# A change to a kernel

A Trainium2 kernel in raw Bass. Each change is traced through the code before it is run; then its result is given, and at the end why.

## The inputs

From the reference program:

~~~python
kernel_name = 'mk_recurrent_d2_jaxref_r8_ea5fa5'
~~~

The reference program's inputs, by name, type and shape:

~~~text
L0_attn_x: float32 [2, 512, 512]
L0_ffn_gate_w: float32 [512, 8]
L0_ffn_up_w: float32 [512, 1024]
L0_ffn_down_w: float32 [1024, 512]
L0_ffn_fc1_w: float32 [512, 256]
L0_ffn_fc2_w: float32 [256, 512]
L0_ffn_expert_w: float32 [256, 256]
L0_ffn_ln_gamma: float32 [512]
L0_ffn_ln_beta: float32 [512]
L1_attn_norm_w: float32 [512]
L1_attn_in_proj_w: float32 [18560, 512]
L1_attn_conv_w: float32 [10240, 4]
L1_attn_conv_b: float32 [10240]
L1_attn_dt_bias: float32 [128]
L1_attn_A_log: float32 [128]
L1_attn_Dp: float32 [128]
L1_attn_gnorm_w: float32 [8192]
L1_attn_out_proj_w: float32 [512, 8192]
L1_ffn_gate_q: int32 [1792, 512]
L1_ffn_gate_s: float32 [1792, 4]
L1_ffn_up_q: int32 [1792, 512]
L1_ffn_up_s: float32 [1792, 4]
L1_ffn_down_q: int32 [512, 1792]
L1_ffn_down_s: float32 [512, 14]
~~~

## The kernel

This version passes the check below. Parts that the changes do not touch are left out, as marked.

~~~python
from contextlib import ExitStack
import concourse.bass as bass
from concourse import mybir
F32 = mybir.dt.float32
U32 = mybir.dt.uint32
I32 = mybir.dt.int32
F32R = mybir.dt.float32r
ALU = mybir.AluOpType
ACT = mybir.ActivationFunctionType
P = 128
T = 1024
NT = T // P
D = 512
KD = D // P
NB = 2
SEQ = T // NB
TB = SEQ // P
TOPK = 6
EPS = 1e-5
UP = 1024
KU = UP // P
LAT = 256
KL = LAT // P
NE = 8
HEADS = 128
HP = 64
GROUPS = 8
NST = 128
HG = HEADS // GROUPS
CG = HG * HP
KC = CG // P
DI = HEADS * HP
CONV = 4
INT = 1792
KI = INT // P
GU = 2 * KD * P
TURN_STEP = 6
GROUP_N = 3 * NT * HG + 4 * HG
class Sems:
    def __init__(self, nc, ctx):
        self.nc, self.ctx = nc, ctx
    def __call__(self, name):
        return self.ctx.enter_context(self.nc.semaphore(name))
def chain_on(eng, sem):
    n = [0]
    def link(ins):
        n[0] += 1
        ins.then_inc(sem, 1)
        eng.wait_ge(sem, n[0])
    return link
def three_passes(nc, dst, l_hi, l_lo, r_hi, r_lo, start, stop):
    nc.tensor.matmul(dst, l_hi, r_hi, start=start, stop=False)
    nc.tensor.matmul(dst, l_hi, r_lo, start=False, stop=False)
    return nc.tensor.matmul(dst, l_lo, r_hi, start=False, stop=stop)
def layer0(nc, a, x1, x1_mv, ident, x1_dram, x1_stored, table):
    with ExitStack() as ctx:
        sem = Sems(nc, ctx)
        def sb(name, shape, dt=F32):
            return ctx.enter_context(nc.sbuf_tensor(name, shape, dt))
# ... lines 60 to 95 left out
        at = sb("at", [P, NT, 8], U32)
# ... lines 97 to 102 left out
        ps_a = ctx.enter_context(nc.psum_tensor("ps_a", [P, 4, 512], F32))
        ps_d = ctx.enter_context(nc.psum_tensor("ps_d", [P, 4, 512], F32))
# ... lines 105 to 135 left out
        A_N, D_N = 2 * KD + KU + 2 * KL, 3 * TB
        def a_dft(n, m): return NT + A_N * n + m
        def a_up(n, m): return NT + A_N * n + KD + m
        def a_lat(n, m): return NT + A_N * n + KD + KU + m
        def a_exo(n, m): return NT + A_N * n + KD + KU + KL + m
        def a_rout(n, t): return NT + A_N * n + KD + KU + 2 * KL + t
        def d_corr(n, t): return D_N * n + t
        def d_log(n, t): return D_N * n + TB + t
        def d_shared(n, t): return D_N * n + 2 * TB + t
# ... lines 145 to 173 left out
            def turn(eng_sem, i, base=4):
                if i >= base:
                    pe.wait_ge(eng_sem, i - base + 1)
# ... lines 177 to 253 left out
        def up_hi(act, k):
            nc.scalar.activation(upw_hi[:, k, :], upw[:, k, :], ACT.Copy).then_inc(up_hi_ready, 1)
        @block.scalar
        def _(act):
# ... lines 258 to 269 left out
            for n in range(NB):
# ... lines 271 to 283 left out
                for m in range(KU):
                    i = a_up(n, m)
                    act.wait_ge(pe_a, i + 1)
                    if n:
                        act.wait_ge(pe_d, d_shared(n - 1, TB - 1) + 1)
                    nc.scalar.activation(hid[:, m, :], ps_a[:, i % 4, :], ACT.Relu).then_inc(act_took, 1)
                for m in range(KL):
                    i = a_lat(n, m)
# ... lines 292 to 302 left out
                for t in range(TB + 2):
                    g = n * TB + t
                    if t < TB:
# ... lines 306 to 310 left out
                        nc.scalar.activation(routed[:, t % 2, :], ps_a[:, i % 4, :], ACT.Copy,
                                             scale=rsum[:, g:g + 1]).then_inc(act_took, 1)
                    if t >= 2:
                        act.wait_ge(affine_ready, g - 1)
# ... lines 315 to 319 left out
        def _(dve):
            link = chain_on(dve, dve_chain)
            def xn_rest(t):
                c = slice(t * P, (t + 1) * P)
                dve.wait_ge(act_took, t + 1)
                nc.vector.tensor_tensor(xnT_lo[:, :, c], ps_a[:, t % 4, :].rearrange("p (k c) -> p k c", k=KD),
                                        xnT_hi[:, :, c].bitcast(F32), ALU.subtract).then_inc(xn_lo_ready, 1)
            for t in range(NT):
                dve.wait_ge(x_loaded[t], 16)
                link(nc.vector.bn_stats(stats[:, t, :], x1[:, t, :]))
                link(nc.vector.bn_aggr(mv[:, t, :], stats[:, t, :]))
                nc.vector.tensor_scalar(mv[:, t, 1:2], mv[:, t, 1:2], EPS, None, ALU.add).then_inc(var_ready, 1)
            dve.wait_ge(std_ready, 1)
            link(nc.vector.reciprocal(rstd[:], std[:]))
# ... lines 334 to 430 left out
def layer1_inputs(nc, a, xn, mv, x1_stored, ident, ones, h_hi, h_lo, group_dram, acs_dram, g_dram):
    with ExitStack() as ctx:
        sem = Sems(nc, ctx)
        def sb(name, shape, dt=F32):
            return ctx.enter_context(nc.sbuf_tensor(name, shape, dt))
# ... lines 436 to 469 left out
        ps = ctx.enter_context(nc.psum_tensor("m_ps", [P, 8, 512], F32))
# ... lines 471 to 500 left out
        group_ready = sem("m_group_ready")
# ... lines 502 to 515 left out
        def g_store(sp, j):
            sp.wait_ge(g_ready, j + 1)
            sp.dma_start(g_dram[:, j, :], g[:, j % 4, :]).then_inc(g_stored[j % 4], 16)
        def pe_gate_up(pe, m):
            pe.wait_ge(gu_lo_ready, m + 1)
            for n in range(NB):
                if m:
                    pe.wait_ge(inner_ready[n], m)
                for part in range(2):
                    for k in range(KD):
                        at = slice((part * KD + k) * P, (part * KD + k + 1) * P)
                        c = slice(n * SEQ, (n + 1) * SEQ)
                        mm = three_passes(nc, ps[:, 2 * n + part, :], gu_hi[:, m % 2, at], gu_lo[:, m % 2, at],
                                          xn_hi[:, k, c], xn_lo[:, k, c], k == 0, k == KD - 1)
                mm.then_inc(gate_up_done[n], 1)
# ... lines 531 to 544 left out
        def pe_turn(src, first):
            for t in range(NT):
                mm = nc.tensor.transpose(ps[:, first + t // 4, (t % 4) * P:(t % 4 + 1) * P],
                                         src[:, t * P:(t + 1) * P], ident[:])
            mm.then_inc(turned, 1)
        def act_gate_up(act, m):
            act.wait_ge(gu_scaled, m + 1)
            if m >= 2:
                act.wait_ge(gate_up_done[NB - 1], m - 1)
            nc.scalar.activation(gu_hi[:, m % 2, :], gu_w[:, m % 2, :], ACT.Copy).then_inc(gu_hi_ready, 1)
        def act_down(act, i):
            act.wait_ge(d_scaled, i + 1)
            if i >= 2:
                act.wait_ge(down_done, i - 1)
            nc.scalar.activation(d_hi[:, i % 2, :], d_w[:, i % 3, :], ACT.Copy).then_inc(d_hi_ready, 1)
        def act_in(act, i):
            n = i // KI
            act.wait_ge(inner_ready[n], i % KI + 1)
            if i >= 2:
                act.wait_ge(down_done, i - 1)
            nc.scalar.activation(in_hi[:, i % 2, :], gated[:, 0, :] if n == 0 else inner1[:, i % KI, :],
                                 ACT.Copy).then_inc(in_hi_ready, 1)
        def act_out(act, j):
            act.wait_ge(down_done, KI * (j // TB + 1))
            if j >= 4:
                act.wait_ge(g_stored[j % 4], 16 * (j // 4))
            bank = j + 4 if j < TB else j - TB
            nc.scalar.activation(g[:, j % 4, :], ps[:, bank, :], ACT.Silu).then_inc(g_ready, 1)
        def act_exp(act, n):
            act.wait_ge(v_ready, n + 1)
            if n:
                act.wait_ge(acs_ready, n * TB)
            nc.scalar.activation(av, v[:, n, :], ACT.Abs).then_inc(act_chain, 1)
            act.wait_ge(act_chain, n + 1)
            nc.scalar.activation(e, av, ACT.Exp, scale=-1.0).then_inc(e_ready, 1)
        def act_decay(act, n):
            for t in range(n * TB, (n + 1) * TB):
                act.wait_ge(acs_ready, t + 1)
                last = acs[:, (t + 1) * P - 1:(t + 1) * P]
                ins = nc.scalar.activation(decay[:, t * P:(t + 1) * P], acs[:, t * P:(t + 1) * P], ACT.Exp,
                                           bias=last, scale=-1.0)
            ins.then_inc(decay_ready, 1)
            for i, t in enumerate((n * TB + 1, n * TB + 2)):
                ins = nc.scalar.activation(lastdecay[:, 2 * n + i:2 * n + i + 1],
                                           acs[:, (t + 1) * P - 1:(t + 1) * P], ACT.Exp)
            ins.then_inc(decay_ready, 1)
        def dve_log_terms(link, n):
            dve = nc.vector
            dve.wait_ge(e_ready, n + 1)
            dve.tensor_scalar(u1, e, 1.0, None, ALU.add).then_inc(u1_ready, 1)
            dve.wait_ge(u1_ready, n + 1)
            link(dve.tensor_scalar(av, u1, -1.0, None, ALU.add))
            link(dve.tensor_scalar(z, av, 0.0, None, ALU.is_equal))
            link(dve.tensor_tensor(av, av, z, ALU.add))
            link(dve.reciprocal(step, av))
            link(dve.tensor_tensor(step, step, e, ALU.mult))
            link(dve.tensor_tensor(z, z, e, ALU.mult))
        def dve_dt(link, n):
# ... lines 603 to 611 left out
            for t in range(TB):
                at = slice((n * TB + t) * P, (n * TB + t + 1) * P)
                dve.tensor_tensor_scan(acs[:, at], ones[:], step[:, t * P:(t + 1) * P], 0.0, ALU.mult,
                                       ALU.add).then_inc(acs_ready, 1)
        def dve_decay(n):
            dve, c = nc.vector, slice(n * SEQ, (n + 1) * SEQ)
            dve.wait_ge(decay_ready, 2 * (n + 1))
            dve.tensor_tensor(decay[:, c], decay[:, c], dt[:, c], ALU.mult).then_inc(dd_ready, 1)
            for i in (2 * n, 2 * n + 1):
                dve.tensor_scalar(diag[:, i, :], ident[:], lastdecay[:, i:i + 1], None,
                                  ALU.mult).then_inc(diag_ready, 1)
        def dve_group():
            def banks(b):
                return ps[:, b:b + 2, :].rearrange("p b (t g h) -> p (b t) g h", t=4, g=GROUPS)
            def part(i):
                return group[:, :, i * NT * HG:(i + 1) * NT * HG].rearrange("p g (t h) -> p t g h", t=NT)
            dve = nc.vector
            for i, (at, bank) in enumerate(((0, 0), (2, 2), (1, 0))):
                dve.wait_ge(turned, i + 1)
                dve.tensor_copy(part(at), banks(bank)).then_inc(group_ready, 1)
            dve.wait_ge(turned, 4)
            dve.tensor_copy(group[:, :, 3 * NT * HG:].rearrange("p g (c h) -> p c g h", c=4),
                            ps[:, 2, :].rearrange("p (c g h) -> p c g h", c=4, g=GROUPS)).then_inc(group_ready, 1)
        def dve_in_lo(dve, i):
            dve.wait_ge(in_hi_ready, i + 1)
            nc.vector.tensor_tensor(in_lo[:, i % 2, :], gated[:, 0, :] if i < KI else inner1[:, i % KI, :],
                                    in_hi[:, i % 2, :].bitcast(F32), ALU.subtract).then_inc(in_lo_ready, 1)
        def dve_scale_gate_up(dve, m):
            dve.wait_ge(gu_loaded[m % 2], 32 * (m // 2 + 1))
            nc.vector.tensor_tensor(gu_w[:, m % 2, :], gu_q[:, m % 2, :], gu_w[:, m % 2, :],
                                    ALU.mult).then_inc(gu_scaled, 1)
        def dve_scale_down(dve, i):
            dve.wait_ge(d_loaded[i % 3], 32 * (i // 3 + 1))
            nc.vector.tensor_tensor(d_w[:, i % 3, :], d_q[:, i % 3, :], d_w[:, i % 3, :],
                                    ALU.mult).then_inc(d_scaled, 1)
        def dve_turned(dve, t):
            if t < NT:
                if t >= 2:
                    dve.wait_ge(h_turned, t - 1)
                dve.wait_ge(xn_ready, t + 1)
                nc.vector.tensor_scalar(h[:, t % 2, :], xn[:, t, :], rrms[:, t:t + 1], None,
                                        ALU.mult).then_inc(h_ready, 1)
                c = slice(t * P, (t + 1) * P)
                dve.wait_ge(xn_hi_ready, t + 1)
                nc.vector.tensor_tensor(xn_lo[:, :, c], ps[:, t % 2, :].rearrange("p (k c) -> p k c", k=KD),
# ... lines 657 to 668 left out
        def _(sp):
            def load_gate_up(m):
                if m >= 2:
                    sp.wait_ge(gu_lo_ready, m - 1)
                sp.dma_start(gu_q[:, m % 2, :], a["gu_q"][m]).then_inc(gu_loaded[m % 2], 16)
                sp.dma_start(gu_w[:, m % 2, :], a["gu_s"][m:m + 1, :].to_broadcast((P, GU))
                             ).then_inc(gu_loaded[m % 2], 16)
            def load_down(i):
                if i >= 3:
                    sp.wait_ge(d_lo_ready, i - 2)
                m = i % KI
                sp.dma_start(d_q[:, i % 3, :], a["d_q"][m]).then_inc(d_loaded[i % 3], 16)
                sp.dma_start(d_w[:, i % 3, :], a["d_s"][m:m + 1, :].to_broadcast((P, D))
                             ).then_inc(d_loaded[i % 3], 16)
# ... lines 683 to 686 left out
            for m in range(KI):
# ... lines 688 to 692 left out
                if m == TURN_STEP + 2:
                    sp.wait_ge(group_ready, 4)
                    sp.dma_start(group_dram, group[:]).then_inc(stored, 16)
            for i in range(KI, 2 * KI):
# ... lines 697 to 705 left out
        def _(pe):
# ... lines 707 to 735 left out
            for m in range(1, KI):
                if m == TURN_STEP:
# ... lines 738 to 743 left out
                    pe.wait_ge(dd_ready, NB)
                    pe.wait_ge(group_ready, 1)
                    pe_turn(decay, 0)
                    pe.wait_ge(diag_ready, 4)
                    pe.wait_ge(group_ready, 2)
                    mm = nc.tensor.matmul(ps[:, 2, :], ones[:], diag[:].rearrange("p c h -> p (c h)"),
                                          start=True, stop=True)
                    mm.then_inc(turned, 1)
                    pe_down(pe, m - 1)
                    pe.wait_ge(group_ready, 4)
                    pe_gate_up(pe, m)
                    continue
# ... lines 756 to 760 left out
        def _(act):
# ... lines 762 to 781 left out
            act.wait_ge(loaded, 64)
            nc.scalar.activation(aexp[:], alog[:], ACT.Exp).then_inc(aexp_ready, 1)
            for m in range(KI):
                if m and m + 1 < KI:
# ... lines 786 to 810 left out
        def _(dve):
            link = chain_on(dve, dve_chain)
            nc.vector.tensor_scalar(var_eps[:], mv[:, :, 1], EPS, None, ALU.add).then_inc(var_ready, 1)
            dve.wait_ge(std_ready, 1)
            link(nc.vector.reciprocal(rstd[:], std[:]))
# ... lines 816 to 820 left out
            link(nc.vector.tensor_tensor(meansq[:], meansq[:], mv[:, :, 1], ALU.mult))
            nc.vector.tensor_scalar(meansq[:], meansq[:], EPS, None, ALU.add).then_inc(meansq_ready, 1)
            for t in range(2, NT):
                nc.vector.tensor_scalar(xn[:, t, :], xn[:, t, :], mv[:, t, 0:1], rstd[:, t:t + 1],
# ... lines 825 to 865 left out
            def rest_gate_up(m):
                pool.wait_ge(gu_hi_ready, m + 1)
                nc.gpsimd.tensor_tensor(gu_lo[:, m % 2, :], gu_w[:, m % 2, :], gu_hi[:, m % 2, :].bitcast(F32),
                                        ALU.subtract).then_inc(gu_lo_ready, 1)
            def rest_down(i):
                pool.wait_ge(d_hi_ready, i + 1)
                nc.gpsimd.tensor_tensor(d_lo[:, i % 2, :], d_w[:, i % 3, :], d_hi[:, i % 2, :].bitcast(F32),
                                        ALU.subtract).then_inc(d_lo_ready, 1)
# ... lines 874 to 889 left out
BC_SLOT = 2
LOADS = [("HG", k) for k in range(BC_SLOT)] + [("BC", 0)] + [("HG", k) for k in range(BC_SLOT, KC)]
NLOAD = len(LOADS)
CONVS = [2 + k for k in range(BC_SLOT)] + [0, 1] + [2 + k for k in range(BC_SLOT, KC)]
NCONV = len(CONVS)
def slot_jobs(k):
    def ahead(i):
        return i // KC, i % KC
    jobs = [("ST", *ahead(k + 1)), ("DIAG", 0, k), ("OFF", 0, k), ("T", *ahead(k + 2))]
    if k == BC_SLOT:
        jobs += [("H", 1, CONVS.index(0)), ("H", 1, CONVS.index(1))]
    if k == 5:
        jobs += [("CB", 1, 0), ("BT", 1, 0)]
    return jobs + [("G", 1, k), ("H", 1, CONVS.index(2 + k))]
JOBS = [job for k in range(KC) for job in slot_jobs(k)]
PER = {"ST": KC, "DIAG": KC, "OFF": KC, "H": NCONV, "T": KC, "G": KC, "CB": 1, "BT": 1}
BANKS = 4
assert len(JOBS) % BANKS == 0
def mixer(nc, a, acc, ident, ones, h_hi, h_lo, group_dram, acs_dram, x1_dram, g_dram, out):
    with ExitStack() as ctx:
        sem = Sems(nc, ctx)
        def sb(name, shape, dt=F32):
            return ctx.enter_context(nc.sbuf_tensor(name, shape, dt))
        mask = sb("s_mask", [P, P])
        par = sb("s_par", [P, 2, 66])
        steps = sb("s_steps", [P, 2, 3, TB, HG])
# ... lines 916 to 931 left out
        cbt = sb("s_cbt", [P, 2, TB, P])
# ... lines 933 to 935 left out
        rows = sb("s_rows", [P, 4, SEQ])
        lm = sb("s_lm", [P, 4, SEQ])
        scale = sb("s_scale", [P, 2, 3 * P])
# ... lines 939 to 947 left out
        ps = ctx.enter_context(nc.psum_tensor("s_ps", [P, BANKS, 512], F32))
        ps_o = ctx.enter_context(nc.psum_tensor("s_ps_o", [P, TB, 512], F32))
# ... lines 950 to 956 left out
        ssq_done = sem("s_ssq_done")
        ssq_took = sem("s_ssq_took")
        op_done = sem("s_op_done")
        op_took = sem("s_op_took")
        w_hi_ready = sem("s_w_hi_ready")
        w_lo_ready = sem("s_w_lo_ready")
        wo_hi_ready = sem("s_wo_hi_ready")
        wo_lo_ready = sem("s_wo_lo_ready")
        skip_ready = sem("s_skip_ready")
        tap_ready = sem("s_tap_ready")
        conv_chain = sem("s_conv_chain")
        th_ready = sem("s_th_ready")
        tile_ready = sem("s_tile_ready")
        tg_ready = sem("s_tg_ready")
        state_chain = sem("s_state_chain")
        diff_ready = sem("s_diff_ready")
        exp_ready = sem("s_exp_ready")
        scale_ready = sem("s_scale_ready")
        m_ready = sem("s_m_ready")
        pool_chain = sem("s_pool_chain")
        y_ready = sem("s_y_ready")
        y_hi_ready = sem("s_y_hi_ready")
        y_lo_ready = sem("s_y_lo_ready")
        sq_ready = sem("s_sq_ready")
        ssq_ready = sem("s_ssq_ready")
        rms_ready = sem("s_rms_ready")
        rrms_ready = sem("s_rrms_ready")
        back = [sem(f"s_back{n}") for n in range(NB)]
        product_ready = sem("s_product_ready")
        out_ready = sem("s_out_ready")
        out_stored = sem("s_out_stored")
        class Unit:
            def __init__(self, g, b, first=False, last=False):
                self.g, self.b, self.u, self.first, self.last = g, b, 2 * g + b, first, last
                self.scans = not (isinstance(g, int) and g < 0)
            def ahead(self, n):
                if n == 1:
                    return Unit(self.g + self.b, 1 - self.b, first=not self.scans)
                return self if n == 0 else Unit(self.g - 1 + self.b, 1 - self.b)
            def at(self, per, i):
                return self.u * per + i + 1
        def exists(un, job):
            return not un.last if job[1] else un.scans
        def bank_free(pe, un, job):
            pos, owner = JOBS.index(job) - BANKS, un
# ... lines 1002 to 1012 left out
        def before(un):
            return Unit(-1, 1) if un.first else un.ahead(-1)
        def bank(job):
            return ps[:, JOBS.index(job) % BANKS, :]
        def load_slot(v, c):
            return (v.b + c) % 2, NLOAD * v.g + (NLOAD * v.b + c) // 2 + 1
        def loads_of(k):
            return [c for c in range(NLOAD) if LOADS[c] == ("HG", k) or k == BC_SLOT and LOADS[c][0] == "BC"]
        def loads_at_start(k):
            return loads_of(k) if k == 0 else [LOADS.index(("HG", k))] if k == BC_SLOT else []
        def loads_ahead(k):
            return [c for c in loads_of(k + 1) if c not in loads_at_start(k + 1)] if k + 1 < KC else []
        def conv_tile(v, i):
            j = CONVS[i]
            return bT[:, v.b, :] if j == 0 else cT[:, v.b, :] if j == 1 else hid[:, j - 2, :]
        def channel_tile_before(un, k):
            if not (un.scans if k == 0 else not un.last):
                return None
            i = CONVS.index(2 + (k - 1) % KC)
            return un.ahead(1 if k else 0), i, bank(("H", 1, i))
        UNITS = NB * GROUPS
        x1_b = w_raw[:].rearrange("p b (h d) -> p (b h) d", d=D)
        def ffn_b(t):
            return (cv if t % TB < 2 else th)[:, t % 2, :]
        def sp_back(sp, n):
            if n == 0:
                sp.wait_ge(w_lo_ready, UNITS * NLOAD)
            else:
                sp.wait_ge(out_ready, TB)
            sp.dma_start(x1_b, x1_dram[:, n * TB:(n + 1) * TB, :]).then_inc(back[n], 16)
            if n == 0:
                sp.wait_ge(tile_ready, UNITS * NCONV)
            sp.dma_start(cv[:], g_dram[:, n * TB:n * TB + 2, :]).then_inc(back[n], 16)
            sp.dma_start(th[:], g_dram[:, n * TB + 2:(n + 1) * TB, :]).then_inc(back[n], 16)
        def product(eng, tensor_tensor, t):
            eng.wait_ge(op_took, (UNITS - NB + t // TB) * TB + t % TB + 1)
            eng.wait_ge(back[t // TB], 48)
            tensor_tensor(acc[:, t, :], acc[:, t, :], ffn_b(t), ALU.mult).then_inc(product_ready, 1)
        def dve_total(dve, t):
            dve.wait_ge(product_ready, t + 1)
            dve.wait_ge(back[t // TB], 48)
            nc.vector.tensor_tensor(acc[:, t, :], acc[:, t, :], x1_b[:, t % TB, :], ALU.add).then_inc(out_ready, 1)
        def sp_out(sp, tiles):
            for t in tiles:
                sp.wait_ge(out_ready, t + 1)
                sp.dma_start(out[:, t, :], acc[:, t, :]).then_inc(out_stored, 16)
        def sp_params(sp, v, wait):
            if wait is not None:
                sp.wait_ge(y_hi_ready, wait)
                sp.wait_ge(y_lo_ready, wait)
            sp.dma_start(par[:, v.b], a["par"][:, bass.ds(v.g, 1), :].rearrange("p g c -> p (g c)")
                         ).then_inc(par_loaded[v.b], 16)
            src = group_dram[:, bass.ds(v.g, 1), 0:3 * NT * HG].rearrange("p g (s t h) -> p (g s) (t h)", s=3, t=NT)
            sp.dma_start(steps[:, v.b].rearrange("p s t h -> p s (t h)"),
                         src[:, :, v.b * TB * HG:(v.b + 1) * TB * HG]).then_inc(par_loaded[v.b], 16)
            at = 3 * NT * HG + v.b * 2 * HG
            sp.dma_start(cdecay[:, v.b].rearrange("p c h -> p (c h)"),
                         group_dram[:, bass.ds(v.g, 1), at:at + 2 * HG].rearrange("p g c -> p (g c)")
                         ).then_inc(par_loaded[v.b], 16)
        def sp_load(sp, v, c, free=True):
            slot, _ = load_slot(v, c)
            if free:
                sp.wait_ge(w_lo_ready, v.u * NLOAD + c - 1)
            sp.dma_start(w_raw[:, slot, :], a["w_in"][bass.ds(v.g * NLOAD + c, 1), :, :].rearrange("o p n -> (o p) n")
                         ).then_inc(w_loaded[slot], 16)
        def sp_rows(sp, v, k, free=True):
            for h in (2 * k, 2 * k + 1):
                if free:
                    sp.wait_ge(diff_ready, v.u * HG + h - 3)
                    sp.wait_ge(scale_ready, v.u * HG + h - 3)
                sp.dma_start(rows[:, h % 4, :], acs_dram[bass.ds(v.g * HG + h, 1), v.b * SEQ:(v.b + 1) * SEQ]
                             .to_broadcast((P, SEQ))).then_inc(rows_loaded[h % 4], 16)
        def sp_unit(sp, un):
            v = un.ahead(1)
            if not un.scans:
                sp.dma_start(mask[:], a["mask"]).then_inc(mask_loaded, 16)
            for k in range(KC):
                if un.scans:
                    if not (un.first and k < 2):
                        sp.wait_ge(wo_lo_ready, un.u * KC + k - 1)
                    sp.dma_start(wo_raw[:, k % 2, :], a["w_out"][bass.ds(un.g * KC + k, 1), :, :]
                                 .rearrange("o p n -> (o p) n")).then_inc(wo_loaded[k % 2], 16)
                job = ("T", *divmod(k + 2, KC))
                if exists(un, job):
                    sp_rows(sp, un.ahead(job[1]), job[2], free=un.scans)
                if not un.last:
                    for c in loads_of(k):
                        sp_load(sp, v, c, free=un.scans or c >= 2)
                    if k == 0:
                        sp_params(sp, v, None if un.first or not un.scans else un.u * KC)
                elif k == 1:
                    sp_back(sp, 0)
        def sp_last(sp):
            sp_out(sp, range(TB))
            sp_back(sp, 1)
            sp_out(sp, range(TB, NT))
            sp.wait_ge(out_stored, 16 * NT)
        def pe_project(pe, v, c, half, dst, kind):
            slot, _ = load_slot(v, c)
            pe.wait_ge(w_hi_ready, v.at(NLOAD, c))
            pe.wait_ge(w_lo_ready, v.at(NLOAD, c))
            cols = slice(v.b * SEQ, (v.b + 1) * SEQ)
            for k in range(KD):
                at = slice((half * KD + k) * P, (half * KD + k + 1) * P)
                mm = three_passes(nc, dst, w_hi[:, slot, at], w_lo[:, slot, at], h_hi[:, k, cols], h_lo[:, k, cols],
                                  k == 0, k == KD - 1)
            mm.then_inc(done[kind], 1)
        def pe_cb(pe, v, dst):
            pe.wait_ge(tile_ready, v.at(NCONV, CONVS.index(1)))
            for i in range(TB):
                c = slice(i * P, (i + 1) * P)
                mm = nc.tensor.matmul(dst[:, c], bT[:, v.b, c], cT[:, v.b, c], start=True, stop=True)
            mm.then_inc(done["CB"], 1)
        def pe_bt(pe, v, dst):
            for i in range(TB - 1):
                c = slice(i * P, (i + 1) * P)
                mm = nc.tensor.transpose(dst[:, c], bT[:, v.b, c], ident[:])
            mm.then_inc(done["BT"], 1)
        def pe_turn(pe, v, k, dst):
            pe.wait_ge(tile_ready, v.at(NCONV, CONVS.index(2 + k)))
            for i in range(TB):
                c = slice(i * P, (i + 1) * P)
                mm = nc.tensor.transpose(dst[:, c], hid[:, k, c], ident[:])
            mm.then_inc(done["T"], 1)
        def pe_state(pe, v, k, dst):
            pe.wait_ge(took["BT"], v.at(1, 0))
            pe.wait_ge(took["T"], v.at(KC, k))
            for i in range(TB - 1):
                mm = nc.tensor.matmul(dst[:, i * P:(i + 1) * P], b_l[:, v.b, i, :], hdd[:, k % 2, i, :],
                                      start=True, stop=True)
            mm.then_inc(done["ST"], 1)
        def pe_op(pe, v, k, tiles):
            if tiles[0] == 0:
                for s in (wo_hi_ready, wo_lo_ready, y_hi_ready, y_lo_ready):
                    pe.wait_ge(s, v.at(KC, k))
            for t in tiles:
                c = slice(t * P, (t + 1) * P)
                mm = three_passes(nc, ps_o[:, t, :], y_hi[:, k % 2, c], y_lo[:, k % 2, c], wo_hi[:, k % 2, :],
                                  wo_lo[:, k % 2, :], k == 0, k == KC - 1)
            if tiles[-1] == TB - 1:
                mm.then_inc(op_done, 1)
        def pe_ssq(pe, v, dst):
            pe.wait_ge(ssq_ready, v.at(KC - 1, KC - 2))
            for t in range(TB):
                mm = nc.tensor.matmul(dst[:, 3 * P + t:3 * P + t + 1], ssq[:, t * P:(t + 1) * P], ones[:, 0:1], start=True, stop=True)
            mm.then_inc(ssq_done, 1)
        def pe_unit(pe, un):
            prev = before(un)
            for k in range(KC):
                done_pair = (un, k - 1) if k else (prev, KC - 1)
                for job in slot_jobs(k):
                    kind, n, i = job
                    if exists(un, job):
                        v = un.ahead(n)
                        dst = bank(job)
                        bank_free(pe, un, job)
                        if kind == "CB":
                            pe_cb(pe, v, dst)
                        elif kind == "BT":
                            pe_bt(pe, v, dst)
                        elif kind == "ST":
                            pe_state(pe, v, i, dst)
                        elif kind == "T":
                            pe_turn(pe, v, i, dst)
                        elif kind == "H":
                            j = CONVS[i]
                            c, half = (LOADS.index(("BC", 0)), j) if j < 2 else (LOADS.index(("HG", j - 2)), 0)
                            pe_project(pe, v, c, half, dst, "H")
                        elif kind == "G":
                            pe_project(pe, v, LOADS.index(("HG", i)), 1, dst, "G")
                        elif kind == "DIAG":
                            pe.wait_ge(m_ready, v.at(HG, 2 * k + 1))
                            pe.wait_ge(took["T"], v.at(KC, k))
                            for e in range(2):
                                for j in range(TB):
                                    c = slice(j * P, (j + 1) * P)
                                    mm = nc.tensor.matmul(dst[e * HP:(e + 1) * HP, c],
                                                          hdt[:, k % 2, j, e * HP:(e + 1) * HP],
                                                          lm[:, (2 * k + e) % 4, c], start=True, stop=True)
                            mm.then_inc(done["DIAG"], 1)
                        else:
                            if k == 0 and not un.first:
                                pe_ssq(pe, prev, dst)
                            pe.wait_ge(took["ST"], v.at(KC, k))
                            for j in range(TB - 1):
                                mm = nc.tensor.matmul(dst[:, j * P:(j + 1) * P], state[:, k % 2, j, :],
                                                      cT[:, un.b, (j + 1) * P:(j + 2) * P], start=True, stop=True)
                            mm.then_inc(done["OFF"], 1)
                    if done_pair[0].scans and kind in ("DIAG", "OFF"):
                        if kind == "DIAG" and done_pair[1] == 0 and not un.first:
                            pe.wait_ge(op_took, un.u * TB)
                        pe_op(pe, *done_pair, (0, 1) if kind == "DIAG" else (2, 3))
        def pe_last(pe):
            v = Unit(GROUPS - 1, 1)
            pe_op(pe, v, KC - 1, (0, 1))
            pe_op(pe, v, KC - 1, (2, 3))
            pe.wait_ge(took["OFF"], v.at(KC, KC - 1))
            pe_ssq(pe, v, ps[:, 0, :])
        def act_w(act, v, c, first=False):
            slot, n = load_slot(v, c)
            act.wait_ge(w_loaded[slot], 16 * n)
            if not (first and c < 2):
                act_done(act, v, c - 2)
            nc.scalar.activation(w_hi[:, slot, :], w_raw[:, slot, :], ACT.Copy).then_inc(w_hi_ready, 1)
        def act_done(eng, v, c):
            u = v.u if c >= 0 else v.u - 1
            kind, k = LOADS[c % NLOAD]
            eng.wait_ge(done["H"], u * NCONV + CONVS.index(1 if kind == "BC" else 2 + k) + 1)
        def act_diff(act, v, k, first=False):
            if not first:
                act.wait_ge(done["DIAG"], v.u * KC + k - 1)
            for h in (2 * k, 2 * k + 1):
                act.wait_ge(rows_loaded[h % 4], 16 * (v.u * (HG // 4) + h // 4 + 1))
                for i in range(TB):
                    c = slice(i * P, (i + 1) * P)
                    ins = nc.scalar.activation(lm[:, h % 4, c], rows[:, h % 4, c], ACT.Relu,
                                               bias=steps[:, v.b, 2, i, h:h + 1], scale=-1.0)
                ins.then_inc(diff_ready, 1)
        def act_exps(act, v, k):
            for h in (2 * k, 2 * k + 1):
                act.wait_ge(diff_ready, v.at(HG, h))
                nc.scalar.activation(lm[:, h % 4, :], lm[:, h % 4, :], ACT.Exp, scale=-1.0).then_inc(exp_ready, 1)
        def act_scale(act, v, k, first=False):
            if not first:
                act.wait_ge(took["OFF"], v.u * KC + k - 1)
            for h in (2 * k, 2 * k + 1):
                e = h % 2
                nc.scalar.activation(scale[e * HP:(e + 1) * HP, k % 2, :], rows[e * HP:(e + 1) * HP, h % 4, P:],
                                     ACT.Exp).then_inc(scale_ready, 1)
        def act_tap(act, v, i, src):
            j = CONVS[i]
            act.wait_ge(done["H"], v.at(NCONV, i))
            act.wait_ge(par_loaded[v.b], 48 * (v.g + 1))
            if not v.first or i >= 2:
                act.wait_ge(tile_ready, v.u * NCONV + i - 1)
            nc.scalar.activation(cv[:, i % 2, :], src, ACT.Identity,
                                 bias=par[:, v.b, 40 + j:41 + j],
                                 scale=par[:, v.b, 4 * j + 3:4 * j + 4]).then_inc(tap_ready, 1)
        def act_tanh(act, v, i):
            act.wait_ge(took["H"], v.at(NCONV, i))
            nc.scalar.activation(th[:, i % 2, :], cv[:, i % 2, :], ACT.Tanh, scale=0.5).then_inc(th_ready, 1)
        def act_gate(act, v, k, src):
            act.wait_ge(done["G"], v.at(KC, k))
            if not v.first or k:
                act.wait_ge(took["G"], v.u * KC + k)
            nc.scalar.activation(tg[:], src, ACT.Tanh, scale=0.5).then_inc(tg_ready, 1)
        def act_y(act, un, k):
            act.wait_ge(y_ready, un.at(KC, k))
            if not (un.first and k < 2):
                act.wait_ge(op_done, un.u * KC + k - 1)
            nc.scalar.activation(y_hi[:, k % 2, :], ysum[:, k % 2, :], ACT.Copy,
                                 scale=par[:, un.b, 58 + k:59 + k]).then_inc(y_hi_ready, 1)
        def act_sq(act, un, k):
            if k >= 2:
                act.wait_ge(ssq_ready, un.u * (KC - 1) + max(k - 2, 1))
            elif not un.first:
                act.wait_ge(ssq_ready, un.u * (KC - 1))
            nc.scalar.activation(sq[:, k % 2, :], ysum[:, k % 2, :], ACT.Square).then_inc(sq_ready, 1)
        def act_wo(act, un, k):
            act.wait_ge(wo_loaded[k % 2], 16 * (un.u * (KC // 2) + k // 2 + 1))
            if not (un.first and k < 2):
                act.wait_ge(op_done, un.u * KC + k - 1)
            nc.scalar.activation(wo_hi[:, k % 2, :], wo_raw[:, k % 2, :], ACT.Copy).then_inc(wo_hi_ready, 1)
        def act_rms(act, v):
            act.wait_ge(ssq_took, v.at(1, 0))
            nc.scalar.activation(rms[:], meansq[:], ACT.Sqrt).then_inc(rms_ready, 1)
        def act_unit(act, un):
            v = un.ahead(1)
            b_at, c_at = CONVS.index(0), CONVS.index(1)
            for k in range(KC):
                tile = channel_tile_before(un, k)
                job = ("T", *divmod(k + 2, KC))
                two_on = (un.ahead(job[1]), job[2]) if exists(un, job) else None
                b_and_c = k == BC_SLOT and not un.last
                if tile:
                    act_tap(act, *tile)
                if not un.last:
                    for c in loads_at_start(k):
                        act_w(act, v, c, not un.scans)
                if not un.scans and not b_and_c:
                    for c in loads_ahead(k):
                        act_w(act, v, c, not un.scans)
                if two_on:
                    act_diff(act, *two_on, not un.scans)
                if tile:
                    act_tanh(act, *tile[:2])
                if k == 0 and un.scans and not un.first:
                    act_rms(act, un.ahead(-1))
                if two_on:
                    act_exps(act, *two_on)
                    act_scale(act, *two_on, not un.scans)
                if b_and_c:
                    act_tap(act, v, b_at, bank(("H", 1, b_at)))
                if un.scans:
                    act_wo(act, un, k)
                if k == 0 and not un.last:
                    act_gate(act, v, k, bank(("G", 1, k)))
                if un.scans and not un.last and not b_and_c:
                    for c in loads_ahead(k):
                        act_w(act, v, c, not un.scans)
                if un.scans:
                    act_y(act, un, k)
                if b_and_c:
                    act_tap(act, v, c_at, bank(("H", 1, c_at)))
                    act_tanh(act, v, b_at)
                if k and not un.last:
                    act_gate(act, v, k, bank(("G", 1, k)))
                if b_and_c:
                    for c in loads_ahead(k):
                        act_w(act, v, c, not un.scans)
                    act_tanh(act, v, c_at)
                if un.scans:
                    act_sq(act, un, k)
        def dve_state(dve, v, k, src, c):
# ... lines 1327 to 1333 left out
            for e in range(2):
                h, cols = 2 * k + e, slice(e * HP, (e + 1) * HP)
                ins = nc.vector.scalar_tensor_tensor(
                    state[:, k % 2, c, cols], state[:, k % 2, c - 1, cols], cdecay[:, v.b, c - 1, h:h + 1],
                    src[:, c * P + e * HP:c * P + (e + 1) * HP], ALU.mult, ALU.add)
            ins.then_inc(state_chain if c == 1 else took["ST"], 1)
        def dve_turn(dve, v, k, src):
            dve.wait_ge(done["T"], v.at(KC, k))
            pair = slice(2 * k, 2 * k + 2)
            by_head = src.rearrange("p (c h e) -> p c h e", c=TB, h=2)
            nc.vector.tensor_tensor(hdd[:, k % 2].rearrange("p c (h e) -> p c h e", h=2), by_head[:, 0:TB - 1],
                                    steps[:, v.b, 1, 0:TB - 1, pair].unsqueeze(3).to_broadcast((P, TB - 1, 2, HP)),
                                    ALU.mult)
            nc.vector.tensor_tensor(hdt[:, k % 2].rearrange("p c (h e) -> p c h e", h=2), by_head,
                                    steps[:, v.b, 0, :, pair].unsqueeze(3).to_broadcast((P, TB, 2, HP)),
                                    ALU.mult).then_inc(took["T"], 1)
        def dve_m(dve, v, h):
            dve.wait_ge(exp_ready, v.at(HG, h))
            nc.vector.tensor_tensor(lm[:, h % 4, :], lm[:, h % 4, :], cbt[:, v.b].rearrange("p c i -> p (c i)"),
                                    ALU.mult).then_inc(m_ready, 1)
        def dve_conv(dve, v, i, src, d):
            j = CONVS[i]
            if d == 1:
                dve.wait_ge(tap_ready, v.at(NCONV, i))
            else:
                dve.wait_ge(conv_chain, (v.u * NCONV + i) * 2 + d - 1)
            dst = cv[:, i % 2, d:]
            nc.vector.scalar_tensor_tensor(dst, src[:, 0:SEQ - d], par[:, v.b, 4 * j + 3 - d:4 * j + 4 - d],
                                           dst, ALU.mult, ALU.add).then_inc(conv_chain if d < 3 else took["H"], 1)
        def dve_silu(dve, v, i):
            dve.wait_ge(th_ready, v.at(NCONV, i))
            nc.vector.scalar_tensor_tensor(conv_tile(v, i), th[:, i % 2, :], 1.0, cv[:, i % 2, :], ALU.add,
                                           ALU.mult).then_inc(tile_ready, 1)
        def dve_gate(dve, v, k, src):
            dve.wait_ge(tg_ready, v.at(KC, k))
            if not v.first:
                dve.wait_ge(y_ready, (v.u - 1) * KC + k + 1)
            nc.vector.scalar_tensor_tensor(gate[:, k, :], tg[:], 1.0, src, ALU.add, ALU.mult).then_inc(took["G"], 1)
        def dve_cb(dve, v, src):
            dve.wait_ge(done["CB"], v.at(1, 0))
            nc.vector.tensor_tensor(cbt[:, v.b], src.rearrange("p (c i) -> p c i", c=TB),
                                    mask[:].unsqueeze(1).to_broadcast((P, TB, P)), ALU.mult).then_inc(took["CB"], 1)
        def dve_bt(dve, v, src):
            dve.wait_ge(done["BT"], v.at(1, 0))
            nc.vector.tensor_copy(b_l[:, v.b].rearrange("p c n -> p (c n)"), src[:, 0:3 * P]).then_inc(took["BT"], 1)
        def dve_skip(dve, v):
            dve.wait_ge(par_loaded[v.b], 48 * (v.g + 1))
            nc.vector.tensor_scalar(skip4[:, v.b], par[:, v.b, 50:58], 4.0, None, ALU.mult).then_inc(skip_ready, 1)
        def dve_y_lo(dve, un, k):
            dve.wait_ge(y_hi_ready, un.at(KC, k))
            nc.vector.scalar_tensor_tensor(y_lo[:, k % 2, :], ysum[:, k % 2, :], par[:, un.b, 58 + k:59 + k],
                                           y_hi[:, k % 2, :].bitcast(F32), ALU.mult,
                                           ALU.subtract).then_inc(y_lo_ready, 1)
        def dve_ssq(dve, v, src):
            dve.wait_ge(ssq_done, v.at(1, 0))
            nc.vector.tensor_scalar(meansq[:], src[:, 3 * P:3 * P + TB], 1.0 / CG, 256 * EPS, ALU.mult,
                                    ALU.add).then_inc(ssq_took, 1)
        def dve_out(dve, v):
            dve.wait_ge(rms_ready, v.at(1, 0))
            nc.vector.reciprocal(rrms[:], rms[:]).then_inc(rrms_ready, 1)
            dve.wait_ge(rrms_ready, v.at(1, 0))
            dve.wait_ge(op_done, v.at(KC, KC - 1))
            for t in range(TB):
                nc.vector.scalar_tensor_tensor(acc[:, v.b * TB + t, :], ps_o[:, t, :], rrms[:, t:t + 1],
                                               acc[:, v.b * TB + t, :], ALU.mult, ALU.add).then_inc(op_took, 1)
        def dve_y(dve, un, k):
# ... lines 1400 to 1404 left out
            nc.vector.scalar_tensor_tensor(ysum[:, k % 2, :], hid[:, k, :], skip4[:, un.b, k:k + 1],
                                           bank(("DIAG", 0, k)), ALU.mult, ALU.add).then_inc(took["DIAG"], 1)
            dve.wait_ge(done["OFF"], un.at(KC, k))
            dve.wait_ge(scale_ready, un.at(HG, 2 * k + 1))
            if k == 0 and not un.first:
                dve_ssq(dve, un.ahead(-1), bank(("OFF", 0, 0)))
# ... lines 1411 to 1460 left out
        def dve_last(dve):
            v = Unit(GROUPS - 1, 1)
            dve_ssq(dve, v, ps[:, 0, :])
            dve_out(dve, v)
            for t in range(TB, NT):
                product(dve, nc.vector.tensor_tensor, t)
            for t in range(TB, NT):
                dve_total(dve, t)
        def pool_w(pool, v, c):
            slot, _ = load_slot(v, c)
            pool.wait_ge(w_hi_ready, v.at(NLOAD, c))
            nc.gpsimd.tensor_tensor(w_lo[:, slot, :], w_raw[:, slot, :], w_hi[:, slot, :].bitcast(F32),
                                    ALU.subtract).then_inc(w_lo_ready, 1)
        def pool_sum(pool, un, k):
            pool.wait_ge(sq_ready, un.at(KC, k))
            if k > 1:
                pool.wait_ge(ssq_ready, un.u * (KC - 1) + k - 1)
            elif not un.first:
                pool.wait_ge(ssq_done, un.u)
            nc.gpsimd.tensor_tensor(ssq[:], sq[:, 0, :] if k == 1 else ssq[:], sq[:, k % 2, :],
                                    ALU.add).then_inc(ssq_ready, 1)
        def pool_y(pool, un, k):
            pool.wait_ge(took["OFF"], un.at(KC, k))
            nc.gpsimd.tensor_tensor(ysum[:, k % 2, P:], ysum[:, k % 2, P:], yoff[:, k % 2, :],
                                    ALU.add).then_inc(pool_chain, 1)
            pool.wait_ge(pool_chain, un.at(KC, k))
            nc.gpsimd.tensor_tensor(ysum[:, k % 2, :], ysum[:, k % 2, :], gate[:, k, :],
                                    ALU.mult).then_inc(y_ready, 1)
            pool.wait_ge(wo_hi_ready, un.at(KC, k))
            nc.gpsimd.tensor_tensor(wo_lo[:, k % 2, :], wo_raw[:, k % 2, :], wo_hi[:, k % 2, :].bitcast(F32),
                                    ALU.subtract).then_inc(wo_lo_ready, 1)
# ... lines 1492 to 1511 left out
        def schedule(eng, unit, end):
            unit(eng, Unit(-1, 1))
            unit(eng, Unit(0, 0, first=True))
            with eng.Fori(0, GROUPS - 1) as g:
                unit(eng, Unit(g, 1))
                unit(eng, Unit(g + 1, 0))
            unit(eng, Unit(GROUPS - 1, 1, last=True))
            if end:
                end(eng)
        with nc.Block() as block:
            @block.sync
            def _(sp):
                schedule(sp, sp_unit, sp_last)
            @block.tensor
            def _(pe):
                schedule(pe, pe_unit, pe_last)
            @block.scalar
            def _(act):
                schedule(act, act_unit, lambda e: act_rms(e, Unit(GROUPS - 1, 1)))
            @block.vector
            def _(dve):
                schedule(dve, dve_unit, dve_last)
            @block.gpsimd
            def _(pool):
                schedule(pool, pool_unit, None)
def program(nc, a, out):
    with ExitStack() as ctx:
        def sb(name, shape, dt=F32):
            return ctx.enter_context(nc.sbuf_tensor(name, shape, dt))
        def dram(name, shape):
            return nc.dram_tensor(name, shape, F32, kind="Internal").ap()
# ... lines 1543 to 1572 left out
    def lay(m):
        return np.ascontiguousarray(m.reshape(KD, P, -1).transpose(1, 0, 2)).astype(np.float32)
# ... lines 1575 to 1577 left out
def kernel(**inputs):
# ... lines 1579 to 1581 left out
    def c(v):
        return np.ascontiguousarray(v)
# ... lines 1584 to 1610 left out
    arrays["par"] = c(np.stack(par, 1))
    def steps(m):
        return m.reshape(KI, P, KD, P).transpose(0, 3, 2, 1)
    arrays["gu_q"] = c(np.stack([steps(i[f"L1_ffn_{n}_q"]) for n in ("gate", "up")], 2).reshape(KI, P, GU))
# ... lines 1615 to 1620 left out
    a = {k: nc.dram_tensor(f"in_{k}", v.shape, mybir.dt.from_np(v.dtype), kind="ExternalInput").ap()
         for k, v in arrays.items()}
    out = nc.dram_tensor("out", (T, D), F32, kind="ExternalOutput").ap()
# ... lines 1624 to 1627 left out
~~~

## The check

Each version is built for the chip and then run in the instruction-level simulator with its race detector on. The run must end, and the outputs must be finite and agree with the reference within bounds. A version can fail by a data race, a semaphore race, a deadlock, NaN or inf, wrong values, a read of memory that it has not written, or a refusal by the build. The simulator fills memory that was never written with NaN and refuses most reads of bytes that still belong to an earlier tile.

## Change 1, to the kernel above

~~~diff
--- before.py
+++ after.py
@@ -628,7 +628,10 @@
             dve = nc.vector
             for i, (at, bank) in enumerate(((0, 0), (2, 2), (1, 0))):
                 dve.wait_ge(turned, i + 1)
-                dve.tensor_copy(part(at), banks(bank)).then_inc(group_ready, 1)
+                if at == 2:
+                    dve.tensor_scalar(part(at), banks(bank), -1.0, None, ALU.mult).then_inc(group_ready, 1)
+                else:
+                    dve.tensor_copy(part(at), banks(bank)).then_inc(group_ready, 1)
             dve.wait_ge(turned, 4)
             dve.tensor_copy(group[:, :, 3 * NT * HG:].rearrange("p g (c h) -> p c g h", c=4),
                             ps[:, 2, :].rearrange("p (c g h) -> p c g h", c=4, g=GROUPS)).then_inc(group_ready, 1)
@@ -969,7 +972,6 @@
         tile_ready = sem("s_tile_ready")
         tg_ready = sem("s_tg_ready")
         state_chain = sem("s_state_chain")
-        diff_ready = sem("s_diff_ready")
         exp_ready = sem("s_exp_ready")
         scale_ready = sem("s_scale_ready")
         m_ready = sem("s_m_ready")
@@ -1078,7 +1080,7 @@
         def sp_rows(sp, v, k, free=True):
             for h in (2 * k, 2 * k + 1):
                 if free:
-                    sp.wait_ge(diff_ready, v.u * HG + h - 3)
+                    sp.wait_ge(exp_ready, v.u * HG + h - 3)
                     sp.wait_ge(scale_ready, v.u * HG + h - 3)
                 sp.dma_start(rows[:, h % 4, :], acs_dram[bass.ds(v.g * HG + h, 1), v.b * SEQ:(v.b + 1) * SEQ]
                              .to_broadcast((P, SEQ))).then_inc(rows_loaded[h % 4], 16)
@@ -1183,8 +1185,8 @@
                         elif kind == "DIAG":
                             pe.wait_ge(m_ready, v.at(HG, 2 * k + 1))
                             pe.wait_ge(took["T"], v.at(KC, k))
-                            for e in range(2):
-                                for j in range(TB):
+                            for j in range(TB):
+                                for e in range(2):
                                     c = slice(j * P, (j + 1) * P)
                                     mm = nc.tensor.matmul(dst[e * HP:(e + 1) * HP, c],
                                                           hdt[:, k % 2, j, e * HP:(e + 1) * HP],
@@ -1218,20 +1220,16 @@
             u = v.u if c >= 0 else v.u - 1
             kind, k = LOADS[c % NLOAD]
             eng.wait_ge(done["H"], u * NCONV + CONVS.index(1 if kind == "BC" else 2 + k) + 1)
-        def act_diff(act, v, k, first=False):
+        def act_exps(act, v, k, first=False):
             if not first:
                 act.wait_ge(done["DIAG"], v.u * KC + k - 1)
             for h in (2 * k, 2 * k + 1):
                 act.wait_ge(rows_loaded[h % 4], 16 * (v.u * (HG // 4) + h // 4 + 1))
                 for i in range(TB):
                     c = slice(i * P, (i + 1) * P)
-                    ins = nc.scalar.activation(lm[:, h % 4, c], rows[:, h % 4, c], ACT.Relu,
-                                               bias=steps[:, v.b, 2, i, h:h + 1], scale=-1.0)
-                ins.then_inc(diff_ready, 1)
-        def act_exps(act, v, k):
-            for h in (2 * k, 2 * k + 1):
-                act.wait_ge(diff_ready, v.at(HG, h))
-                nc.scalar.activation(lm[:, h % 4, :], lm[:, h % 4, :], ACT.Exp, scale=-1.0).then_inc(exp_ready, 1)
+                    ins = nc.scalar.activation(lm[:, h % 4, c], rows[:, h % 4, c], ACT.Exp,
+                                               bias=steps[:, v.b, 2, i, h:h + 1])
+                ins.then_inc(exp_ready, 1)
         def act_scale(act, v, k, first=False):
             if not first:
                 act.wait_ge(took["OFF"], v.u * KC + k - 1)
@@ -1293,13 +1291,12 @@
                     for c in loads_ahead(k):
                         act_w(act, v, c, not un.scans)
                 if two_on:
-                    act_diff(act, *two_on, not un.scans)
+                    act_exps(act, *two_on, not un.scans)
                 if tile:
                     act_tanh(act, *tile[:2])
                 if k == 0 and un.scans and not un.first:
                     act_rms(act, un.ahead(-1))
                 if two_on:
-                    act_exps(act, *two_on)
                     act_scale(act, *two_on, not un.scans)
                 if b_and_c:
                     act_tap(act, v, b_at, bank(("H", 1, b_at)))
@@ -1349,8 +1346,9 @@
                                     ALU.mult).then_inc(took["T"], 1)
         def dve_m(dve, v, h):
             dve.wait_ge(exp_ready, v.at(HG, h))
-            nc.vector.tensor_tensor(lm[:, h % 4, :], lm[:, h % 4, :], cbt[:, v.b].rearrange("p c i -> p (c i)"),
-                                    ALU.mult).then_inc(m_ready, 1)
+            nc.vector.scalar_tensor_tensor(lm[:, h % 4, :], lm[:, h % 4, :], 1.0,
+                                           cbt[:, v.b].rearrange("p c i -> p (c i)"),
+                                           ALU.min, ALU.mult).then_inc(m_ready, 1)
         def dve_conv(dve, v, i, src, d):
             j = CONVS[i]
             if d == 1:
~~~

### Trace

1. The diff, hunk by hunk.
 - `dve_group`: part 2 of `group` is written by `tensor_scalar(..., -1.0, None, ALU.mult)` instead of a copy. It touches PSUM banks 2-3, `group` and `group_ready`.
 - The semaphore `diff_ready` is removed.
 - `sp_rows`: the wait on `diff_ready` becomes a wait on `exp_ready`, with the same value. It guards `rows`.
 - DIAG: loops `e` and `j` swap. They touch `dst`, `hdt` and `lm`.
 - `act_diff` and `act_exps` merge into one Exp pass over 128-column pieces of `rows`, with bias `steps[..., 2, ...]` and no negative scale. `exp_ready` is incremented after the fourth piece.
 - `act_unit`: the merged call sits where `act_diff` stood.
 - `dve_m`: `tensor_tensor` mult becomes `scalar_tensor_tensor` with min against 1.0, then mult by `cbt`.

2. `dve_group`. The tuple is `((0, 0), (2, 2), (1, 0))`, so `at == 2` holds on the trip i=1, which reads banks 2 and 3. The third trip has at=1 and follows `pe_turn(decay, 0)`, so part 1 is decay. The increments of `group_ready` remain four in number, so `pe.wait_ge(group_ready, 2)` and `(group_ready, 4)` are met as before. The input is one PSUM tensor of fp32 and the output is SBUF fp32; VectorE may read PSUM. The access patterns are those of the copy. Multiplying by -1.0 is exact.

3. Who else reads part 2? `sp_params` loads three parts into `steps[:, v.b]`. `dve_turn` reads `steps[:, v.b, 1, ...]` and `steps[:, v.b, 0, ...]`. `cdecay` starts at `3 * NT * HG + v.b * 2 * HG`, past part 2. The only printed reader of index 2 is the bias of the Exp, which is changed to match. The sign is therefore consistent.

4. Row slots. Do loads overwrite rows still being read? For v.u=0, h=4, the load waits `exp_ready >= 1` and `scale_ready >= 1`: head 0 has finished both reads of slot 0. For v.u=1, h=0, it waits 16+0-3=13, so heads 0 to 12 of unit 0 are done, and head 12 is the last user of slot 0. For the last unit, v.u=15, h=15, the value is 252, which is head 11 (240+12), again the last user of slot 3. `ins.then_inc(exp_ready, 1)` is on the fourth piece. The Trainium skill states that ScalarE's queue is strict FIFO, and the same one-increment-per-head form covered the Relu reads. One increment per head remains, so the counts hold.

5. `lm` slots. The merged pass for k=2 writes slots 0 and 1 (heads 4, 5) after `act.wait_ge(done["DIAG"], v.u * KC + k - 1)` = 1 for unit 0, that is DIAG of pair 0, which read those slots. For k=0 of unit 1 the value is 8+0-1=7, pair 6 of unit 0, heads 12 and 13, slots 0 and 1. DIAG itself waits on `m_ready`, so the DVE write is finished too. The old wait `act.wait_ge(diff_ready, v.at(HG, h))` protected an in-place second pass that no longer exists. `dve_m` waits `exp_ready >= v.at(HG, h)`, the end of the whole row.

6. Bias bytes. Is `steps` landed before the bias is read? The merged call stands after `act_tap(act, *tile)`, which waits `par_loaded[v.b] >= 48 * (v.g + 1)`. In the opening unit the T jobs at k=6 and 7 are for the next unit, and at k=6 the tile is non-None. The position relative to `act_tap` is unchanged. This closes.

7. Could the earlier position of Exp produce a cycle? Its waits are `done["DIAG"]` and `rows_loaded`, both of which `act_diff` had at that place. `act_tanh` and `act_rms` stay after it, as they stayed after `act_diff`. `sp_rows` now waits on a count produced no later than the `scale_ready` it already needed. No cycle appears.

8. DIAG order. Old order: e=0 j=0..3, then e=1 j=0..3; new order: (0,0),(0,1) as (j,e) pairs up to (3,1). Each matmul has `start=True, stop=True` on its own 64 partitions and 128 columns, so no partial sum is open when another start clears bits. Partitions 0-63 and 64-127 lie in separate quadrants. The last matmul in both orders is j=3, e=1, and it carries the increment; the Trainium skill's tensor engine page says matmuls complete in program order.

9. `dve_m`. `lm[:, h % 4, :]` and the flattened `cbt` are both [128, 512] fp32 in SBUF, with 1.0 an immediate, and the output equals the first input elementwise. Two tensor inputs starting at partition 0 are legal. No new memory appears.

10. Values. Old: `Relu(bias - rows)` and then `Exp(scale=-1)`, giving exp(-max(acs_s - acs_l, 0)), at most 1 everywhere. New: exp(acs_l - acs_s), with the partition position s and column l. On the kept triangle l >= s, acs falls along the chunk, so the exponent is at most 0 and the value agrees; the min changes nothing material. On the masked triangle l < s the exponent is positive. How large is it? acs is a running sum over 128 positions (`tensor_tensor_scan` restarts with 0.0 per t) of dt times a negative factor whose size comes from `aexp`, an exp of `alog`. dt comes from the stable softplus of `v`.

11. Overflow test. fp32 exp overflows above about 88.7. Column 0 against partition 127 sums 127 steps, so a mean decay step above 0.70 in any of 128 heads suffices. With a factor of 1 and dt = ln 2 = 0.693 the sum is already 88.0. Any head with a factor of 2 and that dt gives 176. The inputs are not printed, but a spread over 128 heads and 1024 positions makes a crossing likely. The Relu clamp kept this region at exp(0)=1; the new code clamps only after the Exp has written `lm`.

12. What becomes of inf? `ALU.min` with 1.0 turns inf into 1, and `cbt` holds 0 there from the `mask` multiply, so the product is 0 and no NaN reaches DIAG. The final outputs would be finite and right. The inf itself, however, is written to SBUF by the activation and read by the vector engine, which is a non-finite value on the way.

13. Weighing. Synchronization, legality and the kept triangle all close. The riskiest new access is the Exp write into `lm` over the masked triangle. `ALU.min, ALU.mult` closes it numerically but not for a check that rejects inf in an intermediate. The data range and the strictness on intermediates are not certain. The forecast is that an overflow to inf at the activation is met first, with a pass as the main alternative.

Verdict before the run: it produces NaN or inf (chance of passing: 42 in 100).

### Result

The version produced NaN or inf.

~~~text
NonfiniteError: dt.float32@s_rows_set:[[2048, 128], [1, 128]]_acted has 4261 nonfinite elements, 26.007080078125%
~~~

## Why change 1 failed

Another version passed the same check. Against the failing version (the hunks that bear on the fault; 3 others are left out):

~~~diff
--- before.py
+++ after.py
@@ -628,10 +628,7 @@
             dve = nc.vector
             for i, (at, bank) in enumerate(((0, 0), (2, 2), (1, 0))):
                 dve.wait_ge(turned, i + 1)
-                if at == 2:
-                    dve.tensor_scalar(part(at), banks(bank), -1.0, None, ALU.mult).then_inc(group_ready, 1)
-                else:
-                    dve.tensor_copy(part(at), banks(bank)).then_inc(group_ready, 1)
+                dve.tensor_copy(part(at), banks(bank)).then_inc(group_ready, 1)
             dve.wait_ge(turned, 4)
             dve.tensor_copy(group[:, :, 3 * NT * HG:].rearrange("p g (c h) -> p c g h", c=4),
                             ps[:, 2, :].rearrange("p (c g h) -> p c g h", c=4, g=GROUPS)).then_inc(group_ready, 1)
@@ -1220,16 +1218,20 @@
             u = v.u if c >= 0 else v.u - 1
             kind, k = LOADS[c % NLOAD]
             eng.wait_ge(done["H"], u * NCONV + CONVS.index(1 if kind == "BC" else 2 + k) + 1)
-        def act_exps(act, v, k, first=False):
+        def act_diff(act, v, k, first=False):
             if not first:
                 act.wait_ge(done["DIAG"], v.u * KC + k - 1)
             for h in (2 * k, 2 * k + 1):
                 act.wait_ge(rows_loaded[h % 4], 16 * (v.u * (HG // 4) + h // 4 + 1))
                 for i in range(TB):
                     c = slice(i * P, (i + 1) * P)
-                    ins = nc.scalar.activation(lm[:, h % 4, c], rows[:, h % 4, c], ACT.Exp,
-                                               bias=steps[:, v.b, 2, i, h:h + 1])
-                ins.then_inc(exp_ready, 1)
+                    ins = nc.scalar.activation(lm[:, h % 4, c], rows[:, h % 4, c], ACT.Relu,
+                                               bias=steps[:, v.b, 2, i, h:h + 1], scale=-1.0)
+                ins.then_inc(diff_ready, 1)
+        def act_exps(act, v, k):
+            for h in (2 * k, 2 * k + 1):
+                act.wait_ge(diff_ready, v.at(HG, h))
+                nc.scalar.activation(lm[:, h % 4, :], lm[:, h % 4, :], ACT.Exp, scale=-1.0).then_inc(exp_ready, 1)
         def act_scale(act, v, k, first=False):
             if not first:
                 act.wait_ge(took["OFF"], v.u * KC + k - 1)
@@ -1291,12 +1293,13 @@
                     for c in loads_ahead(k):
                         act_w(act, v, c, not un.scans)
                 if two_on:
-                    act_exps(act, *two_on, not un.scans)
+                    act_diff(act, *two_on, not un.scans)
                 if tile:
                     act_tanh(act, *tile[:2])
                 if k == 0 and un.scans and not un.first:
                     act_rms(act, un.ahead(-1))
                 if two_on:
+                    act_exps(act, *two_on)
                     act_scale(act, *two_on, not un.scans)
                 if b_and_c:
                     act_tap(act, v, b_at, bank(("H", 1, b_at)))
@@ -1346,9 +1349,8 @@
                                     ALU.mult).then_inc(took["T"], 1)
         def dve_m(dve, v, h):
             dve.wait_ge(exp_ready, v.at(HG, h))
-            nc.vector.scalar_tensor_tensor(lm[:, h % 4, :], lm[:, h % 4, :], 1.0,
-                                           cbt[:, v.b].rearrange("p c i -> p (c i)"),
-                                           ALU.min, ALU.mult).then_inc(m_ready, 1)
+            nc.vector.tensor_tensor(lm[:, h % 4, :], lm[:, h % 4, :], cbt[:, v.b].rearrange("p c i -> p (c i)"),
+                                    ALU.mult).then_inc(m_ready, 1)
         def dve_conv(dve, v, i, src, d):
             j = CONVS[i]
             if d == 1:
~~~

The fault is the merged pass `nc.scalar.activation(lm[:, h % 4, c], rows[:, h % 4, c], ACT.Exp, bias=steps[:, v.b, 2, i, h:h + 1])`. With part 2 negated, it computes exp(acs_l - acs_s) over a whole 128 by 128 block. acs falls along a chunk, so where l < s the exponent is positive, and fp32 exp overflows above about 88.7.

The message names a `s_rows` operand of 128 partitions by 128 columns. That shape fits this call and not `act_scale`, which reads 64 partitions. Its 4261 elements are 26.007% of 16384, and fit inside the 8128 elements with l < s. The head and chunk are not named.

The deciding rule comes from the message: the simulator rejects a non-finite activation result as it is produced. `ALU.min` in `dve_m` comes one instruction too late.

The repair restores the unnegated copy, `ACT.Relu` with `scale=-1.0`, and then Exp with `scale=-1.0`. Its exponent is never above 0, so the overflow is cured.

On a chip (not run), min(exp(x), 1) equals exp(-relu(-x)), for an infinite or a huge value alike. By the code, only the checker objects.

The trace in hindsight. The forecast was right. Steps 10 to 12 decided it: unclamped positive exponents, a crossing near 88.7, and inf written before `ALU.min`. 

Step 11 guessed at the data range and step 13 at the checker's strictness on intermediates; the message settles both. Step 12 leaned on `mask` holding 0, whose contents are not printed. That support is unneeded, because after the min the value is 1 there, just what the passing Relu and Exp give.

The message comes before any output comparison, so the closings on slots, bank order and values remain arguments from the code, not run for this version.

To carry over. When a clamp before an Exp is moved after it, bound the exponent over the whole tile, including elements that a later min or mask makes harmless, because this simulator rejects inf at the activation itself.
